# A change to a kernel

A Trainium2 kernel in raw Bass. Each change is traced through the code before it is run; then its result is given, and at the end why.

## The inputs

From the reference program:

~~~python
kernel_name = 'mk_conv_attn_hybrid_d2_conv_nchw384_68fdc5'
~~~

The reference program's inputs, by name, type and shape:

~~~text
x: float32 [4, 384, 32, 32]
L0_conv_x_proj_weight: float32 [4, 44, 384]
L0_conv_dt_projs_weight: float32 [4, 384, 12]
L0_conv_dt_projs_bias: float32 [4, 384]
L0_conv_A_logs: float32 [1536, 16]
L0_conv_Ds: float32 [1536]
L0_conv_ln_weight: float32 [384]
L0_conv_ln_bias: float32 [384]
L1_attn_Wq: float32 [384, 384]
L1_attn_Wk: float32 [384, 384]
L1_attn_Wv: float32 [384, 384]
L1_ffn_gate_w: float32 [384, 4]
L1_ffn_gate_b: float32 [4]
L1_ffn_w1: float32 [4, 384, 1536]
L1_ffn_b1: float32 [4, 1536]
L1_ffn_w2: float32 [4, 1536, 384]
L1_ffn_b2: float32 [4, 384]
~~~

## The kernel

This version passes the check below. Parts that the changes do not touch are left out, as marked.

~~~python
from contextlib import ExitStack
import concourse.bass as bass
from concourse import mybir
F32 = mybir.dt.float32
BF16 = mybir.dt.bfloat16
ALU = mybir.AluOpType
ACT = mybir.ActivationFunctionType
AX = mybir.AxisListType
P = 128
NB, C, HH, WW = 4, 384, 32, 32
L = HH * WW
CT = C // P
HALF = 512
NH = L // HALF
K, N, R = 4, 16, 12
BC = 2 * N
TT = L // P
NE, HID = 4, 4 * C
PAIRS = HID // (2 * P)
GROUP = C // 32
EPS = 1e-5
MASKED = -1e30
RING = 3
SCALE = float(C) ** -0.5
DTB, ALOG, DSK, LNW, LNB, CHAN = 0, K, K + K * N, 2 * K + K * N, 2 * K + K * N + 1, 2 * K + K * N + 2
def build(nc, x, xpw, dtw, chan, wqkv, gate_w, gate_b, b1, b2, wpk, gmat, lower, out):
    with ExitStack() as ctx:
        def sb(name, shape, dt=F32):
            return ctx.enter_context(nc.sbuf_tensor(name, shape, dt))
        def sem(name):
            return ctx.enter_context(nc.semaphore(name))
# ... lines 32 to 40 left out
        acc = sb("acc", [P, CT, L])
# ... lines 42 to 54 left out
        ident = sb("ident", [P, P])
# ... lines 56 to 77 left out
        ps = ctx.enter_context(nc.psum_tensor("ps", [P, 8 * HALF], F32))
        def banks(a, n=1):
            return ps[:, a * HALF:(a + n) * HALF]
        PB, PM, PH, PY = 0, 2, 3, 5
        PO = 7
        BLOCKS = [(j, o) for j in range(CT) for o in range(CT) if abs(j - o) <= 1]
# ... lines 84 to 102 left out
        x_full = sem("x_loaded")
        xres_full = sem("residual_loaded")
        gn_step = sem("gn_step")
        gm_full = sem("group_blocks_loaded")
        gn_rstd = sem("gn_rstd")
        u_ready = sem("u_normed")
        acc_init = sem("acc_started")
        misc_full = sem("misc_full")
        misc_free = sem("misc_free")
        split_step = sem("split_step")
        sp_exp = sem("softplus_exp")
        sp_ln = sem("softplus_log")
        sp_corr = sem("softplus_corrected")
        sp_one = sem("softplus_rounded")
        dt_full = sem("dt_full")
        dt_read = sem("dt_read")
        dt_abs = sem("dt_abs")
        dt_dve = sem("dt_step_vector")
        dt_pool = sem("dt_step_gpsimd")
        dtu_dve = sem("dtu_vector")
        dtu_pool = sem("dtu_gpsimd")
        b_full = sem("b_row_full")
        dbu_done = sem("dbu_done")
        da_done = sem("da_done")
        scan_done = sem("scan_done")
        hc_done = sem("hc_done")
        acc_done = sem("acc_done")
        ln_mean = sem("ln_mean")
        ln_cent = sem("ln_centred")
        ln_sq = sem("ln_squared")
        ln_var = sem("ln_var")
        ln_log = sem("ln_log")
        ln_rstd = sem("ln_rstd")
        ln_out = sem("ln_out")
        ssm_act = sem("ssm_activated")
        x1_ssm = sem("x1_from_scan")
        wq_full = sem("wqkv_loaded")
        kv_full = sem("kv_full")
        kv_copy = sem("kv_copied")
        q_full = sem("q_full")
        q_copy = sem("q_copied")
        s_full = sem("scores_full")
        sm_step = sem("softmax_step")
        p_exp = sem("probs_exp")
        p_norm = sem("probs_normed")
        pt_full = sem("probs_turned")
        pt_copy = sem("probs_copied")
        o_full = sem("attn_out_full")
        x1_attn = sem("x1_from_attention")
        g_full = sem("gate_scores_full")
        g_step = sem("gate_step")
        g_exp = sem("gate_exp")
        g_norm = sem("gate_normed")
        g_turn = sem("gate_turned")
        g_copy = sem("gate_copied")
        b2_load = sem("second_biases_loaded")
        b2_full = sem("b2_full")
        b2_add = sem("b2_added")
        w_full = [sem(f"weights_loaded_{i}") for i in range(RING)]
        pair_used = sem("pair_used")
        l1_full = sem("hidden_full")
        gelu_done = sem("gelu_done")
        sel_copy = sem("expert_row_selected")
        gbc_full = sem("gate_row_full")
        gbc_copy = sem("gate_row_copied")
        y_read = sem("expert_out_read")
        x1_ffn = sem("x1_from_experts")
        out_done = sem("out_stored")
        CONST_LOADS = 6
        GN_STEPS, SPLIT_STEPS, GATE_STEPS = 12, 6, 14
        MISC_K = NH + 2 * N
        AHEAD = N - 6
        GN_K = 1
        T_NORM, T_KV, T_TILE, T_GATE = 3, 5, 7, 16
        SIDE = T_GATE + 5
        KV = TT + CT * NH
        E_B = NE * NH
        PAIRS_B = E_B * PAIRS
        block = ctx.enter_context(nc.Block())
        def is_int(i, value):
            return isinstance(i, int) and i == value
        def first_of_all(b, k):
            return is_int(b, 0) and k == 0
        def following(b, k):
            if k + 1 < K:
                return b, k + 1
            return None if is_int(b, NB - 1) else (b + 1, 0)
        def c_use(b, k, n):
            late = n - (AHEAD + 1) if isinstance(n, int) else 0
            halves = min(max(late, 0), NH) if following(b, k) else 0
            sums = 0 if is_int(b, NB - 1) else 2 if k > GN_K else max(late - NH, 0) if k == GN_K else 0
            return b * (K * MISC_K + 2) + n * 2 + (2 + k * MISC_K + NH + halves + sums)
        def rows_use(b, k, s):
            if first_of_all(b, k):
                return 2 + s
            return (c_use(b, k - 1, AHEAD + 1 + s) if k else c_use(b - 1, K - 1, AHEAD + 1 + s)) + 2
        def sums_use(b, stat):
            return stat if is_int(b, 0) else c_use(b - 1, GN_K, AHEAD + 3 + stat) + 2
        def pairs_at(m):
            def before(m):
                return min(m - SIDE + (m // 8 - SIDE // 8), PAIRS_B)
            assert before(K * N - 1) < before(K * N) == PAIRS_B
            return range(before(m), before(m + 1))
        def rev(ap, k):
            return ap[:, ::-1] if k >= 2 else ap
        def by_rows(ap, k):
            return ap.rearrange("p (w h) -> p h w", w=WW) if k % 2 else ap.rearrange("p (h w) -> p h w", w=WW)
        def rows(ap):
            return ap.rearrange("p (h w) -> p h w", w=WW)
        @block.sync
        def _(sp):
# ... lines 214 to 222 left out
            def image(b):
                return x[bass.ds(b, 1)].rearrange("b (t p) l -> p (b t) l", p=P)
            def experts(b, e0, e1):
                with sp.Fori(e0, e1) as e:
                    for chunk in range(NH):
                        for p in range(PAIRS):
                            sp.wait_ge(pair_used, (b * NE + e) * (NH * PAIRS) + (chunk * PAIRS + p + 1))
                            sp.dma_start(ring[:, p % RING, :],
                                         wpk[bass.ds(e * PAIRS + p, 1)].rearrange("g p n -> p (g n)")
                                         ).then_inc(w_full[p % RING], 16)
            def attention_weights(b):
                sp.wait_ge(pair_used, b * PAIRS_B + RING)
                sp.dma_start(wq_sb, wqkv.rearrange("(t p) m n -> p t m n", p=P)).then_inc(wq_full, 16)
            def residual(b):
                sp.dma_start(spare[:], image(b)).then_inc(xres_full, 16)
            def store(b):
                sp.wait_ge(x1_ffn, b * E_B + (E_B + 1))
                sp.dma_start(out[bass.ds(b, 1)].rearrange("b (t p) l -> p (b t) l", p=P), x1[:]).then_inc(out_done, 16)
            def beside(b):
                attention_weights(b - 1)
                sp.wait_ge(q_full, (b - 1) * TT + TT)
                sp.dma_start(b2_sb, b2).then_inc(b2_load, 16)
                sp.wait_ge(g_copy, b)
                if is_int(b, NB - 1):
                    residual(b)
                else:
                    group_blocks()
                    sp.dma_start(spare[:], image(b + 1)).then_inc(x_full, 16)
                experts(b - 1, 0, NE)
                if not is_int(b, NB - 1):
                    sp.wait_ge(u_ready, (b + 1) * CT + CT)
                    residual(b)
                store(b - 1)
            def group_blocks():
                sp.dma_start(gm_w, gmat.rearrange("g p n -> p g n")).then_inc(gm_full, 16)
# ... lines 258 to 275 left out
        def _(pool):
# ... lines 277 to 290 left out
            def image(b):
                for k in range(K):
# ... lines 293 to 295 left out
                    pool.wait_ge(sp_corr, kk * CT + 2)
                    pool.tensor_tensor(step, step, dbu[:, 1, :], ALU.add).then_inc(dt_pool, 1)
                    pool.wait_ge(dt_pool, kk * 2 + 1)
                    pool.tensor_tensor(d, d, step, ALU.add).then_inc(dt_pool, 1)
                    pool.wait_ge(dt_pool, kk * 2 + 2)
                    pool.tensor_tensor(step, d, u[:, 1, :], ALU.mult).then_inc(dtu_pool, 1)
                    def products(n, par):
                        for j in range(CT):
                            if j == 0:
                                pool.wait_ge(misc_free, c_use(b, k, n) + 3)
                            pool.wait_ge(scan_done, (kk * N + n) * CT + (CT + j + 1))
                            pool.tensor_tensor(h[:, j, :], h[:, j, :], cbc[:, par, :], ALU.mult).then_inc(hc_done, 1)
                    with pool.Fori(0, AHEAD, 2) as n:
                        products(n, 0)
# ... lines 310 to 316 left out
        def _(act):
# ... lines 318 to 321 left out
            def norm_squares(c, src, sq):
                for j in range(CT):
                    act.wait_ge(ln_cent, c * CT + (j + 1))
                    act.activation(sq[:, j, :], src[:, j, :], ACT.Square).then_inc(ln_sq, 1)
            def norm_rstd(c, r):
                act.wait_ge(ln_var, c + 1)
                act.activation(r, banks(PH, 2), ACT.Ln, bias=eps_c[:, 0:1]).then_inc(ln_log, 1)
                act.wait_ge(ln_log, c + 1)
                act.activation(r, r, ACT.Exp, scale=-0.5).then_inc(ln_rstd, 1)
            def group_mean(b):
                act.wait_ge(misc_full, sums_use(b, 0) + 1)
                act.activation(gmean[:], banks(PM)[:, 0:CT], ACT.Copy).then_inc(misc_free, 1)
            def group_rstd(b):
                act.wait_ge(misc_full, sums_use(b, 1) + 1)
                act.activation(gvar[:], banks(PM)[:, 0:CT], ACT.Ln, bias=eps_c[:, 0:1]).then_inc(misc_free, 1)
                act.wait_ge(misc_free, sums_use(b, 1) + 2)
                act.activation(grstd[:], gvar[:], ACT.Exp, scale=-0.5).then_inc(gn_rstd, 1)
            def copy_rows(b, k, s):
                if s == 0:
                    act.wait_ge(split_step, (b * K + k) * SPLIT_STEPS + 1)
                act.wait_ge(misc_full, rows_use(b, k, s) + 1)
                act.activation(xd[0:3 * BC + R, s * HALF:(s + 1) * HALF], banks(PM)[0:3 * BC + R, :],
                               ACT.Copy).then_inc(misc_free, 1)
            def step_tile(b, k, j):
                kk = b * K + k
                if not first_of_all(b, k):
                    act.wait_ge(da_done, kk * (N * CT) + (j + 1 - CT))
                act.wait_ge(dt_full, kk * CT + (j + 1))
                act.activation(dt[:, j, :], banks(PB, 2), ACT.Identity,
                               bias=ch[:, j, DTB + k:DTB + k + 1]).then_inc(dt_read, 1)
            def step_exp(b, k, j):
                kk = b * K + k
                act.wait_ge(dt_read, kk * CT + (j + 1))
                act.activation(tmp[:, j, :], dt[:, j, :], ACT.Abs).then_inc(dt_abs, 1)
                act.wait_ge(dt_abs, kk * CT + (j + 1))
                act.activation(tmp[:, j, :], tmp[:, j, :], ACT.Exp, scale=-1.0).then_inc(sp_exp, 1)
            def steps(b, k):
                kk = b * K + k
                step_exp(b, k, 0)
                for j in range(1, CT):
                    step_tile(b, k, j)
                    step_exp(b, k, j)
                c_row(b, k, 0, 0)
                act.wait_ge(dbu_done, kk * (N * CT) + 1)
                for j in range(CT):
                    act.wait_ge(sp_exp, kk * CT + (j + 1))
                    act.activation(dtu[:, j, :], tmp[:, j, :], ACT.Ln, bias=one_c[:, 0:1]).then_inc(sp_ln, 1)
                act.wait_ge(sp_corr, kk * CT + CT)
# ... lines 370 to 379 left out
            def c_half(b, k, n, par, s):
                if s == 0 and not (first_of_all(b, k) and isinstance(n, int) and n == 0):
                    act.wait_ge(hc_done, ((b * K + k) * N + n - 1) * CT + 1)
                act.wait_ge(misc_full, c_use(b, k, n) + (s + 1))
                act.activation(by_rows(cbc[:, par, :], k)[:, s * (HH // NH):(s + 1) * (HH // NH), :],
                               rows(banks(PM)), ACT.Copy).then_inc(misc_free, 1)
            def decays(b, k, n):
                after = following(b, k) if isinstance(n, int) else None
# ... lines 388 to 400 left out
            def state(b, k, n, par):
                decays(b, k, n)
                if not is_int(n, N - 1):
                    c_row(b, k, n + 1, 1 - par)
            def c_row(b, k, n, par):
                for s in range(NH):
                    c_half(b, k, n, par, s)
            def scan_gelu(b):
                for j in range(CT):
                    act.wait_ge(ln_out, b * (3 * CT) + (j + 1))
                    act.activation(x1[:, j, :], x1[:, j, :], ACT.Gelu, scale=ch[:, j, LNW:LNW + 1],
                                   bias=ch[:, j, LNB:LNB + 1]).then_inc(ssm_act, 1)
            def kv_copies(b, i0, i1):
                for i in range(i0, i1):
                    act.wait_ge(kv_full, b * KV + (i + 1))
                    src = banks(PH + i % 2)
                    if i < TT:
                        act.activation(vv[:, i, :], src[:, 0:C], ACT.Copy).then_inc(kv_copy, 1)
                    else:
                        o, s = (i - TT) // NH, (i - TT) % NH
                        act.activation(kt[:, o, s * HALF:(s + 1) * HALF], src, ACT.Copy).then_inc(kv_copy, 1)
            def q_tile(b, i):
                act.wait_ge(q_full, b * TT + (i + 1))
                act.activation(qt[:], banks(PH)[:, 0:C].rearrange("p (t n) -> p t n", t=CT), ACT.Copy).then_inc(q_copy, 1)
            def probs(b, i):
                w = (i + 1) * P
                act.wait_ge(sm_step, b * (3 * TT) + 3 * (i + 1))
                if i >= 2:
                    act.wait_ge(pt_full, b * TT + (i - 1))
                act.activation(prob[i % 2][:, 0:w], banks(PY, 2)[:, 0:w], ACT.Exp, scale=SCALE,
                               bias=nbias[:, i % 2:i % 2 + 1], accum_out=rsum[:, i % 2:i % 2 + 1]).then_inc(p_exp, 1)
            def turned(b, i):
                w = (i + 1) * P
                act.wait_ge(pt_full, b * TT + (i + 1))
                if i >= 1:
                    act.wait_ge(o_full, b * TT + i)
                act.activation(pt[:, 0:w], banks(PH, 2)[:, 0:w], ACT.Copy).then_inc(pt_copy, 1)
            def gate_exp(b):
                act.wait_ge(g_step, b * GATE_STEPS + 3)
                act.activation(gp, gs, ACT.Exp).then_inc(g_exp, 1)
            def gate_rows(b):
                act.wait_ge(g_turn, b + 1)
                act.activation(gt, banks(PY, 2)[0:NE, :], ACT.Copy).then_inc(g_copy, 1)
            def gate_row(b, q):
                if q % PAIRS != 1:
                    return
                ec = q // PAIRS
                act.wait_ge(gbc_full, b * E_B + (ec + 1))
                act.activation(gbc[:], banks(PY), ACT.Copy).then_inc(gbc_copy, 1)
# ... lines 450 to 459 left out
            def side(b, m):
                if m == 0:
                    norm_squares(b * 3, x1, tmp)
                if m == 1:
                    norm_rstd(b * 3, t1)
                if m == 2:
                    scan_gelu(b)
                if m == T_NORM:
                    norm_squares(b * 3 + 1, xln, tmp)
                if m == T_NORM + 1:
                    norm_rstd(b * 3 + 1, rstd)
                if m == T_KV:
                    kv_copies(b, 0, TT)
                if m == T_KV + 1:
                    kv_copies(b, TT, KV)
                i = m - T_TILE
                if 1 <= i <= TT:
                    turned(b, i - 1)
                if 0 <= i < TT:
                    probs(b, i)
                if 0 <= i + 1 < TT:
                    q_tile(b, i + 1)
                if m == T_GATE:
                    norm_squares(b * 3 + 2, xln, spare)
                if m == T_GATE + 1:
                    norm_rstd(b * 3 + 2, rstd)
                if m == T_GATE + 2:
                    gate_exp(b)
                if m == T_GATE + 3:
                    gate_rows(b)
            def beside(b):
                for k in range(K):
                    for n in range(N):
                        m = k * N + n
                        if m < SIDE:
                            state(b, k, n, n % 2)
                            side(b - 1, m)
                            continue
                        decays(b, k, n)
                        for i, q in enumerate(pairs_at(m)):
                            activate(b - 1, q)
                            if i == 0 and n < N - 1:
                                c_row(b, k, n + 1, 1 - n % 2)
                            gate_row(b - 1, q)
            group_mean(0)
            group_rstd(0)
            copy_rows(0, 0, 0)
            copy_rows(0, 0, 1)
            step_tile(0, 0, 0)
            steps(0, 0)
            for k in range(K):
                state(0, k, 0, 0)
                state(0, k, 1, 1)
                with act.Fori(2, AHEAD, 2) as n:
                    state(0, k, n, 0)
                    state(0, k, n + 1, 1)
                for n in range(AHEAD, N):
                    state(0, k, n, n % 2)
            with act.Fori(1, NB - 1) as b:
                beside(b)
            beside(NB - 1)
            for m in range(SIDE):
                side(NB - 1, m)
            for q in range(PAIRS_B):
                activate(NB - 1, q)
                gate_row(NB - 1, q)
        @block.vector
        def _(dve):
            for s in (x1_ssm, split_step, dtu_dve, misc_free, hc_done, gelu_done, dbu_done, y_read, x1_ffn, out_done):
                dve.sem_inc(s, 1)
            dve.sem_inc(scan_done, CT)
            dve.sem_inc(acc_done, CT)
            dve.sem_inc(pair_used, RING)
            dve.wait_ge(c_exp, 1)
            dve.tensor_scalar(nega, nega, -1.0, None, ALU.mult).then_inc(c_dve, 1)
            dve.tensor_reduce(dsum[:], ch[:, :, DSK:DSK + K], AX.X, ALU.add).then_inc(c_dve, 1)
            dve.wait_ge(c_dve, 2)
            def norm_centre(c, src, dst, bank):
                dve.wait_ge(ln_mean, c + 1)
                for j in range(CT):
                    dve.tensor_tensor(dst[:, j, :], src[:, j, :], banks(bank, 2), ALU.subtract).then_inc(ln_cent, 1)
            def norm_scale(c, dst, r):
                dve.wait_ge(ln_rstd, c + 1)
                for j in range(CT):
                    dve.tensor_tensor(dst[:, j, :], dst[:, j, :], r, ALU.mult).then_inc(ln_out, 1)
            def channel_stats(b, src):
                g0 = b * GN_STEPS
                dve.wait_ge(x_full, b * 16 + 16)
                for j in range(CT):
                    for s in range(NH):
                        dve.bn_stats(bn[:, j, s, :], src[:, j, s * HALF:(s + 1) * HALF]).then_inc(gn_step, 1)
                dve.wait_ge(gn_step, g0 + 6)
                dve.memset(gvar[:], 0.0)
                for j in range(CT):
                    dve.bn_aggr(mv[:, j, :], bn[:, j, :, :]).then_inc(gn_step, 1)
            def spread(b):
                g0 = b * GN_STEPS
                dve.wait_ge(misc_free, sums_use(b, 0) + 2)
                dve.tensor_tensor(gvar[:], mv[:, :, 0], gmean[:], ALU.subtract).then_inc(gn_step, 1)
                dve.wait_ge(gn_step, g0 + 10)
                dve.tensor_tensor(gvar[:], gvar[:], gvar[:], ALU.mult).then_inc(gn_step, 1)
                dve.wait_ge(gn_step, g0 + 11)
                dve.tensor_tensor(mv[:, :, 1], mv[:, :, 1], gvar[:], ALU.add).then_inc(gn_step, 1)
            def norm_image(b, src):
                dve.wait_ge(gn_rstd, b + 1)
                for j in range(CT):
                    dve.tensor_scalar(u[:, j, :], src[:, j, :], gmean[:, j:j + 1], grstd[:, j:j + 1],
                                      ALU.subtract, ALU.mult).then_inc(u_ready, 1)
            def start_sum(b):
                for j in range(CT):
                    dve.wait_ge(u_ready, b * CT + (j + 1))
                    dve.tensor_scalar(acc[:, j, :], u[:, j, :], dsum[:, j:j + 1], None, ALU.mult).then_inc(acc_init, 1)
            def split_rows(b, k):
                s0 = (b * K + k) * SPLIT_STEPS
                S, rows3 = bcs[:, k % 2, :], 3 * BC
                rest = dbu[:, 0, :]
                done = 0 if first_of_all(b, k) else N - AHEAD - 4
                dve.wait_ge(scan_done, (b * K + k) * (N * CT) + (1 - done) * CT)
                dve.wait_ge(misc_free, rows_use(b, k, NH - 1) + 2)
# ... lines 579 to 589 left out
            def correction(b, k, j):
                kk = b * K + k
                dve.wait_ge(scan_done, kk * (N * CT) + CT)
                dve.wait_ge(sp_exp, kk * CT + (j + 1))
                dve.tensor_scalar(dt[:, j, :], dt[:, j, :], 0.0, None, ALU.max)
                dve.tensor_scalar(dbu[:, j, :], tmp[:, j, :], 1.0, -1.0, ALU.add, ALU.add).then_inc(sp_one, 1)
                dve.wait_ge(sp_one, kk * CT + (j + 1))
                dve.tensor_tensor(dbu[:, j, :], tmp[:, j, :], dbu[:, j, :], ALU.subtract).then_inc(sp_corr, 1)
            def steps(b, k):
                kk = b * K + k
                for i, j in enumerate((0, 2)):
                    d, step = dt[:, j, :], dtu[:, j, :]
                    dve.wait_ge(sp_ln, kk * CT + (j + 1))
                    dve.wait_ge(sp_corr, kk * CT + (j + 1))
                    dve.tensor_tensor(step, step, dbu[:, j, :], ALU.add).then_inc(dt_dve, 1)
                    dve.wait_ge(dt_dve, kk * 4 + (2 * i + 1))
                    dve.tensor_tensor(d, d, step, ALU.add).then_inc(dt_dve, 1)
                    dve.wait_ge(dt_dve, kk * 4 + (2 * i + 2))
                    dve.tensor_tensor(step, d, u[:, j, :], ALU.mult).then_inc(dtu_dve, 1)
            def inputs(b, k, n, first=False):
                g = (b * K + k) * N + n
                for j in range(CT):
                    if first:
                        if j == 1:
                            dve.wait_ge(dtu_pool, (b * K + k) + 1)
                        else:
                            dve.wait_ge(dtu_dve, (b * K + k) * 2 + (j // 2 + 2))
                    if j == 0:
                        dve.wait_ge(b_full, g + 1)
                    dve.wait_ge(scan_done, g * CT + (j + 1))
                    dve.tensor_tensor(by_rows(dbu[:, j, :], k), rows(dtu[:, j, :]), rows(banks(PB, 2)),
                                      ALU.mult).then_inc(dbu_done, 1)
            def scans(b, k, n):
                g = (b * K + k) * N + n
                for j in range(CT):
                    dve.wait_ge(da_done, g * CT + (j + 1))
                    dve.wait_ge(dbu_done, g * CT + (j + 2))
                    dve.wait_ge(acc_done, g * CT + (j + 1))
                    dve.tensor_tensor_scan(rev(h[:, j, :], k), rev(da[:, j, :], k), rev(dbu[:, j, :], k),
                                           0.0, ALU.mult, ALU.add).then_inc(scan_done, 1)
            def sums(b, k, n):
                g = (b * K + k) * N + n
                for j in range(CT):
                    if k == 0 and is_int(n, 0):
                        dve.wait_ge(acc_init, b * CT + (j + 1))
                    dve.wait_ge(hc_done, g * CT + (j + 2))
                    dve.tensor_tensor(rows(acc[:, j, :]), rows(acc[:, j, :]), by_rows(h[:, j, :], k),
                                      ALU.add).then_inc(acc_done, 1)
            def slot(b, k, n, side):
                after = following(b, k)
                more = not is_int(b, NB - 1)
                scans(b, k, n)
                side(0)
                if after and n == AHEAD and k == K - 1:
                    dve.wait_ge(dtu_pool, b * K + K)
                    dve.wait_ge(dtu_dve, b * (2 * K) + (2 * K + 1))
                    norm_image(b + 1, spare)
                if after and n == AHEAD + 3:
                    split_rows(*after)
                if n + 1 < N:
                    inputs(b, k, n + 1)
                side(1)
                if after and n == N - 1:
                    correction(*after, 0)
                    correction(*after, 1)
                sums(b, k, n)
                if more and k == GN_K and n == AHEAD + 1:
                    channel_stats(b + 1, spare)
                if more and k == GN_K and n == AHEAD + 3:
                    spread(b + 1)
                if after and n == N - 1:
                    correction(*after, 2)
                    steps(*after)
                side(2)
            def scan_residual(b):
                dve.wait_ge(xres_full, b * 16 + 16)
                for j in range(CT):
                    dve.wait_ge(ssm_act, b * CT + (j + 1))
                    dve.tensor_tensor(x1[:, j, :], x1[:, j, :], spare[:, j, :], ALU.add).then_inc(x1_ssm, 1)
            def maximum(b, i):
                w, s0, r = (i + 1) * P, b * (3 * TT), i % 2
                sc = banks(PY, 2)
                dve.wait_ge(s_full, b * TT + (i + 1))
                dve.tensor_tensor(sc[:, i * P:w], sc[:, i * P:w], tri[:], ALU.add).then_inc(sm_step, 1)
                dve.wait_ge(sm_step, s0 + (3 * i + 1))
                dve.tensor_reduce(rmax[:, r:r + 1], sc[:, 0:w], AX.X, ALU.max).then_inc(sm_step, 1)
                dve.wait_ge(sm_step, s0 + (3 * i + 2))
                dve.tensor_scalar(nbias[:, r:r + 1], rmax[:, r:r + 1], -SCALE, None, ALU.mult).then_inc(sm_step, 1)
            def weights(b, i):
                w, r = (i + 1) * P, i % 2
                dve.wait_ge(p_exp, b * TT + (i + 1))
                dve.reciprocal(rinv[:, r:r + 1], rsum[:, r:r + 1]).then_inc(p_norm, 1)
                dve.wait_ge(p_norm, b * (2 * TT) + (2 * i + 1))
                dve.tensor_scalar(prob[r][:, 0:w], prob[r][:, 0:w], rinv[:, r:r + 1], None, ALU.mult).then_inc(p_norm, 1)
            def attended(b, i):
                dve.wait_ge(o_full, b * TT + (i + 1))
                t = x1[:, :, i * P:(i + 1) * P]
                dve.tensor_tensor(t, t, banks(PO)[:, 0:C].rearrange("p (t n) -> p t n", t=CT),
                                  ALU.add).then_inc(x1_attn, 1)
            def each(ap):
                return ap.unsqueeze(2).broadcast_to([P, TT, NE])
            def gate(b):
                g0 = b * GATE_STEPS
                count = [0]
                def step(ins):
                    count[0] += 1
                    ins.then_inc(g_step, 1)
                    dve.wait_ge(g_step, g0 + count[0])
                dve.wait_ge(g_full, b + 1)
                step(dve.tensor_tensor(gs, banks(PO)[:, 0:TT * NE].rearrange("p (t e) -> p t e", e=NE),
                                       gb_sb[:].unsqueeze(1).broadcast_to([P, TT, NE]), ALU.add))
                step(dve.tensor_reduce(gr, gs, AX.X, ALU.max))
                step(dve.tensor_tensor(gs, gs, each(gr), ALU.subtract))
                dve.wait_ge(g_exp, b + 1)
                step(dve.tensor_reduce(gr, gp, AX.X, ALU.add))
                step(dve.reciprocal(gi, gr))
                step(dve.tensor_tensor(gp, gp, each(gi), ALU.mult))
# ... lines 707 to 720 left out
            def second_biases(b):
                for i in range(CT * NH):
                    dve.wait_ge(b2_full, b * (CT * NH) + (i + 1))
                    t = x1[:, i // NH, (i % NH) * HALF:(i % NH + 1) * HALF]
                    dve.tensor_tensor(t, t, banks(PH + i % 5), ALU.add).then_inc(b2_add, 1)
            def expert_out(b, ec):
                g = b * E_B + ec
# ... lines 728 to 730 left out
                dve.tensor_tensor(ytmp[:], banks(PY, CT).rearrange("p (t n) -> p t n", t=CT),
                                  gbc[:].unsqueeze(1).broadcast_to([P, CT, HALF]), ALU.mult).then_inc(y_read, 1)
                dve.wait_ge(y_read, g + 2)
                chunk = ec % NH
                t = x1[:, :, chunk * HALF:(chunk + 1) * HALF]
                dve.tensor_tensor(t, t, ytmp[:], ALU.add).then_inc(x1_ffn, 1)
            def side(b, m, part, scan=True):
                i = m - T_TILE
                if part == 1:
                    if 0 <= i < TT:
                        maximum(b, i)
                    if m == 0:
                        dve.wait_ge(out_done, b * 16 + 1)
                        norm_centre(b * 3, acc, x1, PY)
                        if scan:
                            dve.wait_ge(ln_cent, b * (3 * CT) + CT)
                            start_sum(b + 1)
                    if m == T_NORM:
                        norm_centre(b * 3 + 1, x1, xln, PY)
                    if m == T_GATE:
                        norm_centre(b * 3 + 2, x1, xln, PY)
                if part == 2:
                    if m == 1:
                        norm_scale(b * 3, x1, t1)
                    if m == 2:
                        scan_residual(b)
                    if m == T_NORM + 1:
                        norm_scale(b * 3 + 1, xln, rstd)
                    if 0 <= i < TT:
                        weights(b, i)
                    if 1 <= i <= TT:
                        attended(b, i - 1)
                    if m == T_GATE + 1:
                        norm_scale(b * 3 + 2, xln, rstd)
                    if m == T_GATE + 2:
                        gate(b)
                    if m == T_GATE + 4:
                        second_biases(b)
            def experts(b, m):
                for q in pairs_at(m):
                    if q > PAIRS and q % PAIRS == 1:
                        expert_out(b, q // PAIRS - 1)
            def beside(b):
                for k in range(K):
                    for n in range(N):
                        m = k * N + n
                        if m < SIDE:
                            slot(b, k, n, lambda part: side(b - 1, m, part))
                        else:
                            slot(b, k, n, lambda part: experts(b - 1, m) if part == 0 else None)
                        if after_last(b, k, n):
                            continue
                        if n == N - 1:
                            inputs(*following(b, k), 0, True)
                expert_out(b - 1, E_B - 1)
            def after_last(b, k, n):
                return n == N - 1 and following(b, k) is None
            channel_stats(0, u)
            spread(0)
            norm_image(0, u)
            start_sum(0)
            split_rows(0, 0)
            for j in range(CT):
                correction(0, 0, j)
            steps(0, 0)
            inputs(0, 0, 0, True)
            for k in range(K):
                with dve.Fori(0, AHEAD) as n:
                    scans(0, k, n)
                    inputs(0, k, n + 1)
                    sums(0, k, n)
                for n in range(AHEAD, N):
                    slot(0, k, n, lambda part: None)
                inputs(*following(0, k), 0, True)
            with dve.Fori(1, NB - 1) as b:
                beside(b)
            beside(NB - 1)
            for m in range(SIDE):
                for part in range(3):
                    side(NB - 1, m, part, False)
            for ec in range(E_B):
                expert_out(NB - 1, ec)
        @block.tensor
        def _(pe):
            pe.wait_ge(c_load, 16 * CONST_LOADS)
            pe.wait_ge(c_pool, 6)
            def over_channels(bank, src):
                for s in range(NH):
                    for j in range(CT):
                        mm = pe.matmul(banks(bank + s), mean_w[:], src[:, j, s * HALF:(s + 1) * HALF],
                                       start=(j == 0), stop=(j == CT - 1))
                return mm
            def norm_mean(bank, src):
                over_channels(bank, src).then_inc(ln_mean, 1)
            def norm_var(c, sq):
                pe.wait_ge(ln_sq, c * CT + CT)
                over_channels(PH, sq).then_inc(ln_var, 1)
            def group_sums(b, stat):
                if stat == 0:
# ... lines 830 to 832 left out
                for o in range(CT):
                    near = [j for j in range(CT) if (j, o) in BLOCKS]
                    for j in near:
                        mm = pe.matmul(banks(PM)[:, o:o + 1], gm_w[:, BLOCKS.index((j, o)), :],
                                       mv[:, j, stat:stat + 1], start=(j == near[0]), stop=(j == near[-1]))
                mm.then_inc(misc_full, 1)
            def make_rows(b, k, s):
                if k == 0:
                    pe.wait_ge(u_ready, b * CT + CT)
                pe.wait_ge(misc_free, rows_use(b, k, s) + 1)
                for j in range(CT):
                    mm = pe.matmul(banks(PM)[0:3 * BC + R, :], xpw_sb[:, j, k, :],
                                   u[:, j, s * HALF:(s + 1) * HALF], start=(j == 0), stop=(j == CT - 1))
                mm.then_inc(misc_full, 1)
            def step_tile(b, k, j):
                kk = b * K + k
                if j == 0:
                    pe.wait_ge(misc_free, rows_use(b, k, NH - 1) + 2)
                    pe.wait_ge(dbu_done, kk * (N * CT) + 1)
                else:
                    pe.wait_ge(dt_read, kk * CT + j)
                for s in range(NH):
                    mm = pe.matmul(banks(PB + s), dtw_sb[:, k, j * P:(j + 1) * P],
                                   xd[3 * BC:3 * BC + R, s * HALF:(s + 1) * HALF], start=True, stop=True)
                mm.then_inc(dt_full, 1)
            def b_row(b, k, n):
                kk = b * K + k
                S = bcs[0:3 * BC, k % 2, :]
                pe.wait_ge(split_step, kk * SPLIT_STEPS + (SPLIT_STEPS + 1))
                if isinstance(n, int) and n == 0:
                    pe.wait_ge(dt_read, kk * CT + CT)
                else:
                    pe.wait_ge(dbu_done, (kk * N + n) * CT + 1)
                for s in range(NH):
                    mm = pe.matmul(banks(PB + s), sel[0:3 * BC, bass.ds(n, 1), :].rearrange("p a n -> p (a n)"),
                                   S[:, s * HALF:(s + 1) * HALF], start=True, stop=True)
                mm.then_inc(b_full, 1)
            def c_half(b, k, n, s):
                pe.wait_ge(misc_free, c_use(b, k, n) + (s + 1))
                pe.matmul(banks(PM), sel[0:3 * BC, bass.ds(n + N, 1), :].rearrange("p a n -> p (a n)"),
                          bcs[0:3 * BC, k % 2, s * HALF:(s + 1) * HALF], start=True, stop=True).then_inc(misc_full, 1)
            def state_rows(b, k, n):
                b_row(b, k, n)
                c_half(b, k, n, 0)
                c_half(b, k, n, 1)
            def next_direction(b, k, n):
                after = following(b, k)
                if after and n - AHEAD in range(NH):
                    make_rows(*after, n - AHEAD)
                if k == GN_K and not is_int(b, NB - 1):
                    if n == AHEAD + 2:
                        group_sums(b + 1, 0)
                    if n == AHEAD + 3:
                        group_sums(b + 1, 1)
                if after and n == N - 2:
                    step_tile(*after, 0)
            def before_slot(b, k, n):
                if n < N - 1:
                    b_row(b, k, n + 1)
                elif following(b, k):
                    step_tile(*following(b, k), 1)
            def between(b, k, n):
                if n < N - 1:
                    c_half(b, k, n + 1, 0)
                    c_half(b, k, n + 1, 1)
                elif following(b, k):
                    step_tile(*following(b, k), 2)
                    state_rows(*following(b, k), 0)
            def kv_groups(b, i0, i1):
                for i in range(i0, i1):
                    if i >= 2:
                        pe.wait_ge(kv_copy, b * KV + (i - 1))
                    for c in range(CT):
                        if i < TT:
                            mm = pe.matmul(banks(PH + i % 2)[:, 0:C], xln[:, c, i * P:(i + 1) * P],
                                           wq_sb[:, c, 2, :], start=(c == 0), stop=(c == CT - 1))
                        else:
                            o, s = (i - TT) // NH, (i - TT) % NH
                            mm = pe.matmul(banks(PH + i % 2), wq_sb[:, c, 1, o * P:(o + 1) * P],
                                           xln[:, c, s * HALF:(s + 1) * HALF], start=(c == 0), stop=(c == CT - 1))
                    mm.then_inc(kv_full, 1)
            def q_tile(b, i):
                if i == 0:
# ... lines 916 to 918 left out
                for o in range(CT):
                    for c in range(CT):
                        mm = pe.matmul(banks(PH)[:, o * P:(o + 1) * P], wq_sb[:, c, 0, o * P:(o + 1) * P],
                                       xln[:, c, i * P:(i + 1) * P], start=(c == 0), stop=(c == CT - 1))
                mm.then_inc(q_full, 1)
            def scores(b, i):
                w = (i + 1) * P
                if i == 0:
                    pe.wait_ge(kv_copy, b * KV + KV)
                else:
                    pe.wait_ge(p_exp, b * TT + i)
                pe.wait_ge(q_copy, b * TT + (i + 1))
                for a in range(0, w, HALF):
                    z = min(w, a + HALF)
                    for c in range(CT):
                        mm = pe.matmul(banks(PY, 2)[:, a:z], qt[:, c, :], kt[:, c, a:z],
                                       start=(c == 0), stop=(c == CT - 1))
                mm.then_inc(s_full, 1)
            def turn(b, i):
                pe.wait_ge(p_norm, b * (2 * TT) + (2 * i + 2))
                if i + 1 < TT:
                    pe.wait_ge(q_copy, b * TT + (i + 2))
                for s in range(i + 1):
                    mm = pe.transpose(banks(PH, 2)[:, s * P:(s + 1) * P], prob[i % 2][:, s * P:(s + 1) * P], ident[:])
                mm.then_inc(pt_full, 1)
            def attend(b, i):
                if i >= 1:
                    pe.wait_ge(x1_attn, b * TT + i)
                pe.wait_ge(pt_copy, b * TT + (i + 1))
                for o in range(CT):
                    for s in range(i + 1):
                        mm = pe.matmul(banks(PO)[:, o * P:(o + 1) * P], vv[:, s, o * P:(o + 1) * P],
                                       pt[:, s * P:(s + 1) * P], start=(s == 0), stop=(s == i))
                mm.then_inc(o_full, 1)
            def gate_scores(b):
                pe.wait_ge(ln_out, b * (3 * CT) + 3 * CT)
                for t in range(TT):
                    for c in range(CT):
                        mm = pe.matmul(banks(PO)[:, t * NE:(t + 1) * NE], xln[:, c, t * P:(t + 1) * P], gw_sb[:, c, :],
                                       start=(c == 0), stop=(c == CT - 1))
                mm.then_inc(g_full, 1)
            def gate_turn(b):
                pe.wait_ge(g_norm, b * 2 + 2)
                for t in range(TT):
                    mm = pe.transpose(banks(PY, 2)[0:NE, t * P:(t + 1) * P], gp[:, t, :], ident[:])
                mm.then_inc(g_turn, 1)
            def second_biases(b):
                pe.wait_ge(g_copy, b + 1)
                pe.wait_ge(b2_load, b * 16 + 16)
                for i in range(CT * NH):
                    if i == 5:
                        pe.wait_ge(b2_add, b * (CT * NH) + 1)
                    pe.matmul(banks(PH + i % 5), b2_sb[:, i // NH * P:(i // NH + 1) * P],
                              gt[:, (i % NH) * HALF:(i % NH + 1) * HALF], start=True, stop=True).then_inc(b2_full, 1)
            def side(b, m):
                if m == 0:
                    pe.wait_ge(acc_done, b * (K * N * CT) + (K * N * CT + CT))
                    pe.wait_ge(y_read, b * E_B + 1)
                    norm_mean(PY, acc)
                if m == 1:
                    norm_var(b * 3, tmp)
                if m == T_NORM:
                    pe.wait_ge(x1_ssm, b * CT + (CT + 1))
                    norm_mean(PY, x1)
                if m == T_NORM + 1:
                    norm_var(b * 3 + 1, tmp)
                if m == T_KV:
                    pe.wait_ge(wq_full, b * 16 + 16)
                    pe.wait_ge(ln_out, b * (3 * CT) + 2 * CT)
                    kv_groups(b, 0, TT)
                if m == T_KV + 1:
                    kv_groups(b, TT, KV)
                i = m - T_TILE
                if 0 <= i < TT:
                    scores(b, i)
                if 1 <= i <= TT:
                    turn(b, i - 1)
                    attend(b, i - 1)
                if 0 <= i + 1 < TT:
                    q_tile(b, i + 1)
                if m == T_GATE:
                    pe.wait_ge(x1_attn, b * TT + TT)
                    norm_mean(PY, x1)
                if m == T_GATE + 1:
                    norm_var(b * 3 + 2, spare)
                if m == T_GATE + 2:
                    gate_scores(b)
                if m == T_GATE + 3:
                    gate_turn(b)
                if m == T_GATE + 4:
                    second_biases(b)
            def expert_step(b, e, chunk, p, lag, between=lambda: None):
                ec = (b * NE + e) * NH + chunk
                cols = slice(chunk * HALF, (chunk + 1) * HALF)
                w1 = ring[:, p % RING, 0:CT * 2 * P].rearrange("p (t n) -> p t n", t=CT)
                pe.wait_ge(w_full[p % RING], ec * (16 * PAIRS // RING) + 16 * (p // RING + 1))
                pe.wait_ge(gelu_done, ec * (2 * PAIRS) + (2 * p + 1))
                for s in range(2):
                    for c in range(CT):
                        mm = pe.matmul(banks(PH + s), w1[:, c, s * P:(s + 1) * P], xln[:, c, cols],
                                       start=(c == 0), stop=(c == CT - 1))
                    mm.then_inc(l1_full, 1)
                between()
                if p == 1:
                    pe.wait_ge(y_read, ec + 1)
                    if chunk == 0:
                        pe.wait_ge(sel_copy, b * NE + (e + 1))
                    pe.matmul(banks(PY), selc, gt[:, cols], start=True, stop=True).then_inc(gbc_full, 1)
                if p == 0:
                    if lag:
                        expert_second(ec - 1, PAIRS - 1)
                else:
                    expert_second(ec, p - 1)
            def expert_second(ec, p):
# ... lines 1033 to 1036 left out
                for o in range(CT):
                    for s in range(2):
                        mm = pe.matmul(banks(PY + o), w2[:, s, o * P:(o + 1) * P], hid[:, p % 2, s, :],
                                       start=(p == 0 and s == 0), stop=(p == PAIRS - 1 and s == 1))
                mm.then_inc(pair_used, 1)
            def beside(b):
                for k in range(K):
                    for n in range(N):
                        m = k * N + n
                        before_slot(b, k, n)
                        if m < SIDE:
                            between(b, k, n)
                            if n < N - 2:
                                next_direction(b, k, n)
                            side(b - 1, m)
                            if n == N - 2:
                                next_direction(b, k, n)
                            continue
                        for i, q in enumerate(pairs_at(m)):
                            if q == 0:
                                pe.wait_ge(b2_add, (b - 1) * (CT * NH) + CT * NH)
                            expert_step(b - 1, q // (NH * PAIRS), q // PAIRS % NH, q % PAIRS, q > 0,
                                        (lambda: between(b, k, n)) if i == 0 else lambda: None)
                        next_direction(b, k, n)
                expert_second((b - 1) * E_B + (E_B - 1), PAIRS - 1)
            group_sums(0, 0)
            group_sums(0, 1)
            make_rows(0, 0, 0)
            make_rows(0, 0, 1)
            step_tile(0, 0, 0)
            step_tile(0, 0, 1)
            step_tile(0, 0, 2)
            state_rows(0, 0, 0)
            for k in range(K):
                with pe.Fori(0, AHEAD) as n:
                    state_rows(0, k, n + 1)
                for n in range(AHEAD, N):
                    before_slot(0, k, n)
                    between(0, k, n)
                    next_direction(0, k, n)
            with pe.Fori(1, NB - 1) as b:
                beside(b)
            beside(NB - 1)
            for m in range(SIDE):
                side(NB - 1, m)
            pe.wait_ge(b2_add, NB * CT * NH)
            for e in range(NE):
                for chunk in range(NH):
                    for p in range(PAIRS):
                        expert_step(NB - 1, e, chunk, p, e + chunk + p > 0)
            expert_second(NB * E_B - 1, PAIRS - 1)
_INS = ["x", "xpw", "dtw", "chan", "wqkv", "gate_w", "gate_b", "b1", "b2", "wpk", "gmat", "lower"]
def kernel(**inputs):
    import numpy as np
    import concourse.bacc as bacc
    from concourse.bass_utils import run_bass_kernel_spmd
    a = {k: np.ascontiguousarray(v) for k, v in inputs.items()}
    proj = a["L0_conv_x_proj_weight"].transpose(2, 0, 1)
    rows = proj[:, :, R:]
    per_channel = [a["L0_conv_dt_projs_bias"].T,
                   a["L0_conv_A_logs"].reshape(K, C, N).transpose(1, 0, 2).reshape(C, K * N),
                   a["L0_conv_Ds"].reshape(K, C).T, a["L0_conv_ln_weight"][:, None], a["L0_conv_ln_bias"][:, None]]
    w1 = a["L1_ffn_w1"].reshape(NE, CT, P, PAIRS, 2 * P).transpose(0, 3, 2, 1, 4).reshape(NE * PAIRS, P, CT * 2 * P)
    w2 = a["L1_ffn_w2"].reshape(NE, PAIRS, 2, P, C).transpose(0, 1, 3, 2, 4).reshape(NE * PAIRS, P, 2 * C)
    groups = np.arange(C) // GROUP
    gmat = (groups[:, None] == groups[None]).astype(np.float32) / np.float32(GROUP)
    data = {
        "x": a["x"].reshape(NB, C, L),
        "xpw": np.concatenate([rows, rows, rows, proj[:, :, :R]], axis=2),
        "dtw": a["L0_conv_dt_projs_weight"].transpose(2, 0, 1),
        "chan": np.concatenate(per_channel, axis=1),
# ... lines 1108 to 1116 left out
    }
    nc = bacc.Bacc("TRN2", target_bir_lowering=False, num_devices=1)
    arrays, aps = {}, []
    for name in _INS:
        arr = np.ascontiguousarray(data[name])
        arrays[f"in_{name}"] = arr
        aps.append(nc.dram_tensor(f"in_{name}", arr.shape, mybir.dt.from_np(arr.dtype), kind="ExternalInput").ap())
    out = nc.dram_tensor("out_0", (NB, C, L), F32, kind="ExternalOutput").ap()
    build(nc, *aps, out)
    r = run_bass_kernel_spmd(nc, [arrays], core_ids=[0])
    return r.results[0]["out_0"].reshape(NB, C, HH, WW)
~~~

## The check

Each version is built for the chip and then run in the instruction-level simulator with its race detector on. The run must end, and the outputs must be finite and agree with the reference within bounds. A version can fail by a data race, a semaphore race, a deadlock, NaN or inf, wrong values, a read of memory that it has not written, or a refusal by the build. The simulator fills memory that was never written with NaN and refuses most reads of bytes that still belong to an earlier tile.

## Change 1, to the kernel above

~~~diff
--- before.py
+++ after.py
@@ -127,6 +127,7 @@
         scan_done = sem("scan_done")
         hc_done = sem("hc_done")
         acc_done = sem("acc_done")
+        acc_pe = sem("acc_tensor")
         ln_mean = sem("ln_mean")
         ln_cent = sem("ln_centred")
         ln_sq = sem("ln_squared")
@@ -171,6 +172,7 @@
         CONST_LOADS = 6
         GN_STEPS, SPLIT_STEPS, GATE_STEPS = 12, 6, 14
         MISC_K = NH + 2 * N
+        SUM_PE = 2
         AHEAD = N - 6
         GN_K = 1
         T_NORM, T_KV, T_TILE, T_GATE = 3, 5, 7, 16
@@ -529,6 +531,7 @@
                 dve.sem_inc(s, 1)
             dve.sem_inc(scan_done, CT)
             dve.sem_inc(acc_done, CT)
+            dve.sem_inc(acc_pe, SUM_PE)
             dve.sem_inc(pair_used, RING)
             dve.wait_ge(c_exp, 1)
             dve.tensor_scalar(nega, nega, -1.0, None, ALU.mult).then_inc(c_dve, 1)
@@ -619,15 +622,34 @@
                     dve.wait_ge(scan_done, g * CT + (j + 1))
                     dve.tensor_tensor(by_rows(dbu[:, j, :], k), rows(dtu[:, j, :]), rows(banks(PB, 2)),
                                       ALU.mult).then_inc(dbu_done, 1)
-            def scans(b, k, n):
+            def scans(b, k, n, lag=False):
                 g = (b * K + k) * N + n
                 for j in range(CT):
+                    if j == SUM_PE and lag:
+                        last_sum(k, n - 1)
                     dve.wait_ge(da_done, g * CT + (j + 1))
                     dve.wait_ge(dbu_done, g * CT + (j + 2))
-                    dve.wait_ge(acc_done, g * CT + (j + 1))
+                    if is_int(b, 0) and j < SUM_PE:
+                        dve.wait_ge(acc_pe, g * SUM_PE + (j + 1))
+                    else:
+                        dve.wait_ge(acc_done, g * CT + (j + 1))
                     dve.tensor_tensor_scan(rev(h[:, j, :], k), rev(da[:, j, :], k), rev(dbu[:, j, :], k),
                                            0.0, ALU.mult, ALU.add).then_inc(scan_done, 1)
+            def last_sum(k, n):
+                j, g = SUM_PE, k * N + n
+                if is_int(g, 0):
+                    dve.wait_ge(acc_init, CT)
+                dve.wait_ge(hc_done, g * CT + (j + 2))
+                dve.tensor_tensor(rows(acc[:, j, :]), rows(acc[:, j, :]), by_rows(h[:, j, :], k),
+                                  ALU.add).then_inc(acc_done, CT)
             def sums(b, k, n):
+                if is_int(b, 0):
+                    if n == N - 1:
+                        if k == K - 1:
+                            dve.wait_ge(acc_pe, K * N * SUM_PE + SUM_PE)
+                            dve.tensor_copy(acc[:, 0:SUM_PE, :], banks(PH, SUM_PE * NH).rearrange("p (t l) -> p t l", l=L))
+                        last_sum(k, n)
+                    return
                 g = (b * K + k) * N + n
                 for j in range(CT):
                     if k == 0 and is_int(n, 0):
@@ -638,7 +660,7 @@
             def slot(b, k, n, side):
                 after = following(b, k)
                 more = not is_int(b, NB - 1)
-                scans(b, k, n)
+                scans(b, k, n, is_int(b, 0))
                 side(0)
                 if after and n == AHEAD and k == K - 1:
                     dve.wait_ge(dtu_pool, b * K + K)
@@ -795,10 +817,11 @@
             steps(0, 0)
             inputs(0, 0, 0, True)
             for k in range(K):
-                with dve.Fori(0, AHEAD) as n:
-                    scans(0, k, n)
+                scans(0, k, 0)
+                inputs(0, k, 1)
+                with dve.Fori(1, AHEAD) as n:
+                    scans(0, k, n, True)
                     inputs(0, k, n + 1)
-                    sums(0, k, n)
                 for n in range(AHEAD, N):
                     slot(0, k, n, lambda part: None)
                 inputs(*following(0, k), 0, True)
@@ -875,6 +898,21 @@
                 b_row(b, k, n)
                 c_half(b, k, n, 0)
                 c_half(b, k, n, 1)
+            def start_sum():
+                pe.wait_ge(acc_init, SUM_PE)
+                for j in range(SUM_PE):
+                    for s in range(NH):
+                        pe.matmul(banks(PH + j * NH + s), ident[:], acc[:, j, s * HALF:(s + 1) * HALF],
+                                  start=True, stop=False)
+            def sum_state(k, n):
+                g, last = k * N + n, k == K - 1 and is_int(n, N - 1)
+                for j in range(SUM_PE):
+                    pe.wait_ge(hc_done, g * CT + (j + 2))
+                    for s in range(NH):
+                        mm = pe.matmul(banks(PH + j * NH + s), ident[:],
+                                       by_rows(h[:, j, :], k)[:, s * (HH // NH):(s + 1) * (HH // NH), :],
+                                       start=False, stop=last)
+                    mm.then_inc(acc_pe, 1)
             def next_direction(b, k, n):
                 after = following(b, k)
                 if after and n - AHEAD in range(NH):
@@ -1067,12 +1105,15 @@
             step_tile(0, 0, 1)
             step_tile(0, 0, 2)
             state_rows(0, 0, 0)
+            start_sum()
             for k in range(K):
                 with pe.Fori(0, AHEAD) as n:
                     state_rows(0, k, n + 1)
+                    sum_state(k, n)
                 for n in range(AHEAD, N):
                     before_slot(0, k, n)
                     between(0, k, n)
+                    sum_state(k, n)
                     next_direction(0, k, n)
             with pe.Fori(1, NB - 1) as b:
                 beside(b)
~~~

### Trace

1. Hunks in order.
 - A new semaphore `acc_pe` and constant `SUM_PE = 2`.
 - The vector engine seeds `acc_pe` with 2.
 - `scans` gains `lag`, and for image 0 tiles 0 and 1 wait on `acc_pe`.
 - New `last_sum` adds tile 2 into `acc` and increments `acc_done` by CT = 3.
 - `sums` for image 0 acts only at n = 15. At k = 3 it also copies PSUM banks 3-6 into `acc[:, 0:2]`.
 - `slot` passes the lag flag. The vector loop of image 0 peels n = 0 and runs `Fori(1, AHEAD)`.
 - PE gains `start_sum` (identity times `acc`, 4 matmuls, `start=True`) and `sum_state` (identity times `h`, 4 matmuls), called in image 0.

2. Count of `acc_pe`. The seed is 2. Each state adds one increment for j = 0 and one for j = 1.
 - The scan of (g, j) waits for `g * SUM_PE + (j + 1)`. At g = 0 that is 1 and 2, which the seed meets.
 - At g = 1, j = 0 it needs 3, the first increment of `sum_state(0, 0)`. At g = 63, j = 1 it needs 128, which is 2 + 62*2 + 2, the second increment of state 62.
 - The closing wait is `K * N * SUM_PE + SUM_PE` = 130, which is every increment. Only PE increments after the seed, so the numbers name one event each.

3. Count of `acc_done`. The seed is 3 and each `last_sum` adds 3.
 - The scan of j = 2 at g waits for 3g + 3, which is g finished `last_sum` calls.
 - Per direction, `Fori(1, 10)` performs sums 0 to 8, slots 10 to 15 perform 9 to 14, and `sums` at n = 15 performs 15. That is sixteen, none twice.
 - After image 0 the value is 195. Image 1 starts with g = 64 and needs 193 to 195. PE's `side(0, 0)` needs `K * N * CT + CT` = 195. Both agree.
 - Is an increment of 3 on a compute instruction legal? The Trainium skill's overview gives DMA increments of 16 and compute increments of 1. The code otherwise increments engine instructions by 1 and uses larger values only through `sem_inc`. No printed line or tool message refuses 3, so a residual build risk remains.

4. Is the accumulator tile 2 initialised before `last_sum` reads it? In `Fori(1, AHEAD)`, n - 1 is symbolic, so `is_int(g, 0)` is false even for k = 0 and `dve.wait_ge(acc_init, CT)` is never emitted.
 - The Trainium skill's VectorE page warns that the drain does not make a same-engine read-after-write safe without a semaphore.
 - Here, after `start_sum(0)`, the same queue runs `steps(0, 0)`, with `dve.wait_ge(dt_dve, kk * 4 + (2 * i + 1))`. That increment comes from a later vector instruction than the write of `acc[:, 2, :]`.
 - The engine queue is strict FIFO by the skill, and a full wait on a later instruction of the same pipe lies between. Many instructions intervene as well. The missing wait is redundant and closes here.

5. PE start. `pe.wait_ge(acc_init, SUM_PE)` is 2, and tiles 0 and 1 are the first two increments of `start_sum(0)`. `ident` is F32 in SBUF, and PE has waited for `c_load` and `c_pool`.
 - Each matmul has K = 128, M = 128, N = 512, one bank. Banks are 3 + 2j + s, that is 3, 4, 5, 6.
 - In image 0 the other PSUM users are PB (0, 1) and PM (2). Banks 3-7 are used only by `side` and the experts, which begin in image 1.
 - By the skill's PSUM page, `start=True` clears the bits of one bank only. Each of the four banks has its own group, and later matmuls with `start=False` accumulate over all 128 partitions.

6. Orientation. Old: `rows(acc)` plus `by_rows(h, k)`. New: columns s*512 onward receive rows 16s to 16s + 15 of the same view, 16*32 = 512 elements in order h, w.
 - For odd k the moving operand has steps 1 and 32 within a partition. Partitions come from dim 0, so the operand is legal.
 - The output is written as `[P, 512]` and the operand as `[P, 16, 32]`. Element counts agree. Whether the builder wants equal shapes is not shown, and the Trainium skill does not say.
 - The allocation of `h` lies in lines left out; its type is not visible. The default of `sb` is F32.

7. Data ordering of `h`.
 - PE waits `hc_done >= g*CT + j + 2`. With seed 1, product (g, j) brings it exactly there.
 - The next scan into `h[:, j]` waits for `acc_pe`, incremented by the second matmul of that tile. The skill states matmuls complete in program order, so both reads are over.
 - Tile 2 is guarded by `acc_done` in the same way. Image 1's first scans follow the wait for 130 on the same queue.

8. Deadlock in the early loop, trip n.
 - PE runs `state_rows(n + 1)`, then `sum_state(n)`. `b_row(n + 1)` needs inputs n, and `c_half(n + 1, 1)` needs ACT's copy of the first half, which waits for product j = 2 of n - 1 through `hc_done` n*CT + 1. None needs sum n.
 - The vector queue runs scans 0 and 1 of n, `last_sum(n - 1)`, scan 2, then `inputs(n + 1)`, which needs `b_full` from the `state_rows` issued before `sum_state(n)`. The trip n = 9 has the same shape, and the first trip (peeled) has it without `last_sum`.

9. Deadlock in the late slots.
 - At n = 10, `sum_state(10)` precedes `make_rows`. It needs products 10, hence decays 10 and the C row 10. The row copy's misc number follows the C row of n = 11, which ACT copies after decays 10.
 - The group sums of n = 12 take numbers after the C row of 13, copied after decays 12, so a wait for them cannot precede decays 12 in that numbering. `decays` and `group_sums` are partly left out.
 - At n = 14, `step_tile(after, 0)` follows sum 14. ACT's `step_tile` needs `da_done` for state 15 tile 0, so it comes later than decays 14.

10. Deadlock at the end of image 0, k = 3, n = 15. The vector queue waits for `acc_pe` 130 before `correction(*after, 2)` and `steps`. Could PE need these?
 - PE first runs step tiles 1 and 2 and `state_rows(1, 0, 0)`. These need `dt_read` (ACT), `split_step` from slot 13, and one ACT C-half copy.
 - In ACT's `steps`, `c_row(b, k, 0, 0)` stands before `act.wait_ge(dbu_done, ...)` and the `sp_corr` wait, so it needs neither. Then `sum_state(3, 15)` waits only for products 15. No cycle.

11. The final copy. `dve.tensor_copy(acc[:, 0:SUM_PE, :], banks(PH, SUM_PE * NH)...)` reads 2048 fp32 per partition, shape `[P, 2, 1024]` on both sides, after the wait for 130.
 - It has no increment, but the following `last_sum` on the same FIFO engine does, and PE's `norm_mean(PY, acc)` waits for 195.
 - That same wait keeps PE from banks 5 and 6 until the read is over. Bank 3 is next written at m = 1, later still.
 - `start_sum(1)` rewrites `acc` only after `ln_cent`, as before.

12. Weighing. The counts, banks and orders close. The riskiest access is the PSUM copy against image 1's use of banks 5 and 6, closed by `pe.wait_ge(acc_done, b * (K * N * CT) + (K * N * CT + CT))`. What stays open is acceptance by the build: the increment of 3, the 3-D moving operand and the unseen type of `h`. The forecast is a pass, with a build refusal the likeliest alternative.

Verdict before the run: it passes the check (chance of passing: 77 in 100).

### Result

The version passed the check.

## Why change 1 passed

A near version deadlocked:

~~~text
DeadlockException: Deadlock detected!
simulate(): machine quiescent with 15 timeline(s) still parked — deadlock:
  Core 0: DVE waits for an instruction of its own.
  The program has branches, so an instruction said to be still to come may never run.
  Core 0: DVE is stuck at I-7550 (TensorScalarPtr, kernel.py:635): acc_done (Sem132) is 3 and must be >= 4. DVE I-7567 (TensorTensor, kernel.py:642) would add 3, but comes 8 instructions after this wait, on the same engine; 415 more instructions would add to it.
[cut]
~~~

From that version to this one:

~~~diff
--- before.py
+++ after.py
@@ -628,9 +628,10 @@
                     if j == SUM_PE and lag:
                         last_sum(k, n - 1)
+                    dve.wait_ge(da_done, g * CT + (j + 1))
+                    dve.wait_ge(dbu_done, g * CT + (j + 2))
                     if is_int(b, 0) and j < SUM_PE:
                         dve.wait_ge(acc_pe, g * SUM_PE + (j + 1))
-                    dve.wait_ge(da_done, g * CT + (j + 1))
-                    dve.wait_ge(dbu_done, g * CT + (j + 2))
-                    dve.wait_ge(acc_done, g * CT + (j + 1))
+                    else:
+                        dve.wait_ge(acc_done, g * CT + (j + 1))
                     dve.tensor_tensor_scan(rev(h[:, j, :], k), rev(da[:, j, :], k), rev(dbu[:, j, :], k),
                                            0.0, ALU.mult, ALU.add).then_inc(scan_done, 1)
~~~

The easiest place to break is the one-state lag on the vector queue. In trip n, tile 2 of state n-1 is summed by `last_sum(k, n - 1)`, placed between scan 1 and scan 2 of state n. No wait ahead of it on that queue may therefore need `acc_done` to have passed state n-1.

The passing version keeps this with the `else:`. For image 0, tiles 0 and 1 wait on `acc_pe`, which PE increments, in place of `acc_done`; their waits on `da_done` and `dbu_done` stay. Tile 2 waits for `g * CT + 3`, just after `last_sum` has added CT.

The near version made all three tiles wait on `acc_done`. With seed 3, the peeled g = 0 needs 1, 2, 3 and runs. At g = 1, j = 0 the wait needs 1*3 + 1 = 4. The message shows exactly that: `acc_done` is 3, must be >= 4, and the instruction that "would add 3" comes 8 instructions later on the same engine. That is `last_sum`, with `.then_inc(acc_done, CT)`.

The rule comes from the code and the message: an in-order queue cannot pass a wait that only its own later instruction satisfies. In the parent kernel the same `acc_done` wait was safe because `sums(0, k, n)` ran on that queue before the next trip's scans.

The trace in hindsight. Steps 2, 3 and 8 decided it: `acc_pe` runs from its seed of 2 to 130, `acc_done` from 3 to 195, and step 8 sets out the queue order "scans 0 and 1 of n, `last_sum(n - 1)`, scan 2", the order on which the near version stuck. Recounted, 2 + 64*2 = 130 and 3 + 64*3 = 195.

The result settles, for the build and simulator, the doubts of steps 3, 6 and 12: an increment of 3 on a vector instruction, the 3-D moving operand, and the operand type of `h`. Steps 9 and 10 rested in part on left-out lines of `decays`, and step 9 also on `group_sums`. No run on a chip is shown.

To carry over. When a sum is delayed into the middle of the next state's scans on the same queue, check that each wait ahead of it counts only increments from other engines or from instructions already passed, working out the first trip after the seed is used up.
